# A change to a kernel

A Trainium2 kernel in Tile for eight cores. Each change is traced through the code before it is run; then its result is given, and at the end why.

## The inputs

From the reference program:

~~~python
kernel_name = 'mk_sandwich_d1_jaxref_r8_87afa9'
~~~

The reference program's inputs, by name, type and shape, before any split over the cores:

~~~text
L0_attn_x: bfloat16 [8, 1024, 128]
L0_attn_Wq: bfloat16 [128, 512]
L0_attn_Wk: bfloat16 [128, 512]
L0_attn_Wv: bfloat16 [128, 512]
L0_attn_Wa: bfloat16 [128, 512]
L0_attn_ba: bfloat16 [512]
L0_attn_Wo: bfloat16 [512, 128]
L0_attn_gamma: bfloat16 [128]
L0_attn_beta: bfloat16 [128]
L0_ffn_gate_w: bfloat16 [8, 128]
L0_ffn_w_gate: bfloat16 [8, 128, 176]
L0_ffn_w_up: bfloat16 [8, 128, 176]
L0_ffn_w_down: bfloat16 [8, 176, 128]
L0_ffn_sw_gate: bfloat16 [128, 352]
L0_ffn_sw_up: bfloat16 [128, 352]
L0_ffn_sw_down: bfloat16 [352, 128]
~~~

## The kernel

This version passes the check below.

~~~python
from contextlib import ExitStack
import concourse.bass as bass
import concourse.tile as tile
from concourse import mybir
BF = mybir.dt.bfloat16
F32 = mybir.dt.float32
FH = mybir.dt.float16
ALU = mybir.AluOpType
ACT = mybir.ActivationFunctionType
AX = mybir.AxisListType
PE = mybir.EngineType.PE
T = 1024
D = 128
DH = 64
NC = 8
E = 8
LN_EPS = 1e-5
GROUP = [list(range(8))]
ROWS = [128, 128, 96] + [128] * 8 + [112] * 4
def input_shard_spec():
    return {"L0_attn_x": (("core_a", "core_b", "hbm"), None, None)}
def kernel(tc, ins, outs):
    nc = tc.nc
    out = outs[0]
    V, S, G, P = nc.vector, nc.scalar, nc.gpsimd, nc.tensor
    def bc(ap, shape):
        return ap.broadcast_to(shape)
    with (
        tc.sbuf_pool(name="const", bufs=1) as cst,
        tc.sbuf_pool(name="work", bufs=1) as wk,
        tc.psum_pool(name="ps", bufs=1) as ps,
        ExitStack() as stack,
    ):
        wide = [stack.enter_context(tc.psum_pool(name="wide", bufs=1))]
        def big(name, dtype=F32, shape=None):
            return wide[0].tile(shape or [128, 1024], dtype, name=name, tag="big", bufs=3)
        def single(name, tag, dtype=F32, shape=None):
            return wide[0].tile(shape or [128, 512], dtype, name=name, tag=tag, bufs=3)
        def small(name, dtype=F32, shape=None):
            return ps.tile(shape or [128, 512], dtype, name=name, tag="small", bufs=2)
        x = cst.tile([128, NC, D], BF, name="x")
        gam = cst.tile([128, 1], BF, name="gam")
        bet = cst.tile([128, 1], BF, name="bet")
        wz = cst.tile([128, 512], BF, name="wz")
        bap = cst.tile([128, 512], BF, name="bap")
        ws = {n: cst.tile([128, 512], BF, name=n) for n in ("Wa", "Wk", "Wq", "Wv")}
        wo = cst.tile([128, 4, 128], BF, name="wo")
        gw = cst.tile([E, D], BF, name="gw")
        wg = cst.tile([128, 15, 128], BF, name="wg")
        wu = cst.tile([128, 15, 128], BF, name="wu")
        wd = cst.tile([128, 15, 128], BF, name="wd")
        def load_inputs():
            V.memset(wz[:], 0.0)
            V.memset(bap[:], 0.0)
            xsrc = ins["L0_attn_x"][0, :, :].rearrange("(h p c) d -> p h c d", h=2, p=128)
            nc.sync.dma_start(out=x[:, 0:4, :], in_=xsrc[:, 0, :, :])
            nc.scalar.dma_start(out=x[:, 4:8, :], in_=xsrc[:, 1, :, :])
            nc.sync.dma_start(out=gam[:], in_=ins["L0_attn_gamma"][:].unsqueeze(1))
            nc.sync.dma_start(out=bet[:], in_=ins["L0_attn_beta"][:].unsqueeze(1))
            nc.sync.dma_start(out=ws["Wa"][:], in_=ins["L0_attn_Wa"][:, :])
            nc.sync.dma_start(out=bap[0:1, :], in_=ins["L0_attn_ba"][:].unsqueeze(0))
            for n in ("Wk", "Wq", "Wv"):
                nc.sync.dma_start(out=ws[n][:], in_=ins["L0_attn_" + n][:, :])
            nc.sync.dma_start(out=wo[:], in_=ins["L0_attn_Wo"][:, :].rearrange("(h p) d -> p h d", p=128))
            nc.sync.dma_start(out=gw[:], in_=ins["L0_ffn_gate_w"][:, :])
        def load_ffn():
            for w, sn, en in ((wg, "sw_gate", "w_gate"), (wu, "sw_up", "w_up")):
                s_ = ins["L0_ffn_" + sn]
                e_ = ins["L0_ffn_" + en].rearrange("e d f -> d e f")
                nc.sync.dma_start(out=w[:, 0:2, :], in_=s_[:, 0:256].rearrange("d (a f) -> d a f", a=2))
                nc.sync.dma_start(out=w[:, 2, 0:96], in_=s_[:, 256:352])
                nc.sync.dma_start(out=w[:, 3:11, :], in_=e_[:, :, 0:128])
                lo = ins["L0_ffn_" + en].rearrange("(q b) d f -> d b q f", b=2)
                nc.sync.dma_start(out=w[:, 11:15, 0:48], in_=lo[:, 0, :, 128:176])
                nc.sync.dma_start(out=w[:, 11:15, 64:112], in_=lo[:, 1, :, 128:176])
            sd = ins["L0_ffn_sw_down"]
            ed = ins["L0_ffn_w_down"].rearrange("e f d -> f e d")
            nc.sync.dma_start(out=wd[:, 0:2, :], in_=sd[0:256, :].rearrange("(a f) d -> f a d", a=2))
            nc.sync.dma_start(out=wd[0:96, 2, :], in_=sd[256:352, :])
            nc.sync.dma_start(out=wd[:, 3:11, :], in_=ed[0:128, :, :])
            ld = ins["L0_ffn_w_down"].rearrange("(q b) f d -> f b q d", b=2)
            nc.sync.dma_start(out=wd[0:48, 11:15, :], in_=ld[128:176, 0, :, :])
            nc.sync.dma_start(out=wd[64:112, 11:15, :], in_=ld[128:176, 1, :, :])
        ident = cst.tile([128, 128], BF, name="ident")
        idh = cst.tile([128, 128], FH, name="idh")
        nidh = cst.tile([128, 128], FH, name="nidh")
        tri = cst.tile([128, 128], BF, name="tri")
        trc = cst.tile([128, 128], BF, name="trc")
        row0 = cst.tile([128, 128], BF, name="row0")
        ones2 = cst.tile([128, 2], BF, name="ones2")
        mhalf = cst.tile([128, 8], F32, name="mhalf")
        epsc = cst.tile([128, 1], F32, name="epsc")
        gamf = cst.tile([128, 1], F32, name="gamf")
        betf = cst.tile([128, 1], F32, name="betf")
        def constants():
            G.memset(ident[:], 0.0)
            G.affine_select(out=ident[:], in_=ident[:], compare_op=ALU.not_equal, fill=1.0, base=0,
                            pattern=[[-1, 128]], channel_multiplier=1)
            G.memset(tri[:], 1.0)
            G.affine_select(out=tri[:], in_=tri[:], compare_op=ALU.is_ge, fill=0.0, base=0,
                            pattern=[[1, 128]], channel_multiplier=-1)
            V.memset(mhalf[:], -0.5)
            V.memset(ones2[:], 0.0)
            V.memset(ones2[0:64, 0:1], 1.0)
            V.memset(ones2[64:128, 1:2], 1.0)
            V.memset(row0[:], 0.0)
            V.memset(row0[0:1, :], 1.0)
            V.memset(epsc[:], LN_EPS)
            V.tensor_copy(idh[:], ident[:])
            V.tensor_scalar(out=nidh[:], in0=ident[:], scalar1=-0.5, scalar2=None, op0=ALU.mult)
        def late_constants():
            V.tensor_copy(trc[:], tri[:])
            V.tensor_scalar(out=trc[0:64, :], in0=tri[0:64, :], scalar1=-1.0, scalar2=None, op0=ALU.add)
            G.memset(wg[:, 11:15, 48:64], 0.0)
            G.memset(wu[:, 11:15, 48:64], 0.0)
            G.memset(wd[32:64, 11:15, :], 0.0)
            G.memset(wd[96:128, 2, :], 0.0)
            G.memset(wd[96:128, 11:15, :], 0.0)
        st = wk.tile([128, NC, 6], F32, name="st")
        mv = wk.tile([128, NC, 2], F32, name="mv")
        ve = wk.tile([128, 2, NC], F32, name="ve")
        rs = wk.tile([128, 2, NC], F32, name="rs")
        nb = wk.tile([128, NC], F32, name="nb")
        xc = wk.tile([128, NC, D], F32, name="xc")
        z = wk.tile([128, NC, D], FH, name="z")
        xa = wk.tile([128, NC, D], FH, name="xa")
        xnT = wk.tile([128, T], FH, name="xnT")
        sp = wk.tile([128, NC, 512], BF, name="sp")
        nrm = wk.tile([128, NC, 8], F32, name="nrm")
        lnr = wk.tile([128, NC, 8], FH, name="lnr")
        Sb = wk.tile([128, 4, DH, NC - 1], FH, name="Sb")
        oT = wk.tile([128, 4, T], FH, name="oT")
        ss = wk.tile([128, 3, NC], F32, name="ss")
        rr = wk.tile([128, 3, NC], F32, name="rr")
        x1c = wk.tile([128, NC, D], F32, name="x1c")
        x1 = wk.tile([128, NC, D], F32, name="x1")
        hb = wk.tile([128, NC, D], FH, name="hb")
        hT = wk.tile([128, T], FH, name="hT")
        junk = wk.tile([128, 128], F32, name="junk")
        cw = wk.tile([128, NC, E], BF, name="cw")
        cT = wk.tile([E, T], BF, name="cT")
        cd = nc.dram_tensor("cdram", [E, T], BF)
        cb = wk.tile([128, E, T], BF, name="cb")
        woc = cst.tile([128, 4, 128], FH, name="woc")
        wdc = cst.tile([128, 15, 128], BF, name="wdc")
        gwT = cst.tile([128, E], BF, name="gwT")
        res = [wk.tile([128, 4, D], BF, name=f"res{h}") for h in range(2)]
        allr = [wk.tile([128, 8, 4, D], BF, name=f"allr{h}") for h in range(2)]
        def ln_stats(j):
            for c in (2 * j, 2 * j + 1):
                V.bn_stats(out=st[:, c, :], in_=x[:, c, :])
        def ln_rs(j):
            sl = slice(2 * j, 2 * j + 2)
            for c in (2 * j, 2 * j + 1):
                V.bn_aggr(out=mv[:, c, :], in_=st[:, c, :])
            V.tensor_scalar(out=ve[:, 0, sl], in0=mv[:, sl, 1], scalar1=1.0 + LN_EPS, scalar2=LN_EPS * LN_EPS,
                            op0=ALU.mult, op1=ALU.add)
            G.tensor_tensor(out=rs[:, 0, sl], in0=ve[:, 0, sl], in1=mhalf[:, 0:2], op=ALU.pow)
        def ln_nb(j):
            sl = slice(2 * j, 2 * j + 2)
            V.scalar_tensor_tensor(out=nb[:, sl], in0=mv[:, sl, 0], scalar=-1.0, in1=rs[:, 0, sl], op0=ALU.mult, op1=ALU.mult)
        def ln_z(c, on_act):
            if on_act:
                S.activation(out=z[:, c, :], in_=x[:, c, :], func=ACT.Identity, scale=rs[:, 0, c:c + 1], bias=nb[:, c:c + 1])
            else:
                V.tensor_scalar(out=z[:, c, :], in0=x[:, c, :], scalar1=mv[:, c, 0:1], scalar2=rs[:, 0, c:c + 1],
                                op0=ALU.subtract, op1=ALU.mult)
        def ln_t(zp, c):
            P.transpose(zp[:, (c % 4) * 128:(c % 4 + 1) * 128], z[:, c, :], idh[:])
        def ln_evac(zp, h, j, on_act):
            o = xnT[:, h * 512:(h + 1) * 512].rearrange("d (p c) -> d c p", c=4)[:, 2 * j:2 * j + 2, :]
            i = zp[:, 256 * j:256 * j + 256].rearrange("d (c p) -> d c p", c=2)
            if on_act:
                S.activation(out=o, in_=i, func=ACT.Identity, scale=gamf[:], bias=betf[:])
            else:
                V.tensor_scalar(out=o, in0=i, scalar1=gamf[:], scalar2=betf[:], op0=ALU.mult, op1=ALU.add)
        def gates(c):
            ap_ = big("aps", shape=[128, 2, 512])
            for i in range(2):
                P.matmul(ap_[:, i, :], xnT[:, (c + i) * 128:(c + i + 1) * 128], ws["Wa"][:], start=True, stop=False)
                P.matmul(ap_[:, i, :], row0[:], bap[:], start=False, stop=True)
            S.activation(out=sp[:, c:c + 2, :], in_=ap_[:], func=ACT.Softplus, scale=-1.0)
        def proj(w, hp, name):
            t = big(name)
            for i in range(2):
                P.matmul(t[:, i * 512:(i + 1) * 512], ws[w][:, hp * 128:(hp + 1) * 128], xnT[:, i * 512:(i + 1) * 512],
                         start=True, stop=True)
            return t
        sq = [wk.tile([128, T], BF, name=f"sq{hp}", tag="sq", bufs=4) for hp in range(4)]
        def ksquare(hp, on_act):
            kp = proj("Wk", hp, "kn")
            if on_act:
                S.activation(out=sq[hp][:], in_=kp[:], func=ACT.Square)
            else:
                kc = wk.tile([128, T], BF, name="kc")
                V.tensor_copy(kc[:], kp[:])
                V.tensor_tensor(out=sq[hp][:], in0=kc[:], in1=kc[:], op=ALU.mult)
        nps = []
        def norm_sums(hp):
            if hp == 0:
                nps.append(small("nps")[:, 0:64].rearrange("p (c n) -> p c n", c=NC))
            for c in range(NC):
                P.matmul(nps[0][:, c, 2 * hp:2 * hp + 2], sq[hp][:, c * 128:(c + 1) * 128], ones2[:], start=True, stop=True,
                         skip_group_check=True)
        def norms():
            V.tensor_scalar(out=nrm[:], in0=nps[0], scalar1=1e-24, scalar2=None, op0=ALU.max)
            S.activation(out=lnr[:], in_=nrm[:], func=ACT.Ln)
        qt = [wk.tile([128, T], BF, name=f"qt{hp}") for hp in range(4)]
        kt = [wk.tile([128, T], BF, name=f"kt{hp}") for hp in range(4)]
        vv = [wk.tile([128, NC, 2, DH], FH, name=f"v{hp}") for hp in range(4)]
        Dg = wk.tile([128, 4, NC], F32, name="Dg")
        l1s, lbs, eqs, eks, kTs = {}, {}, {}, {}, {}
        def decay_sum(hp):
            l1s[hp] = big("l1")
            for c in range(NC):
                P.matmul(l1s[hp][:, c * 128:(c + 1) * 128], sp[:, c, hp * 128:(hp + 1) * 128], trc[:], start=(c % 4 == 0), stop=False,
                         skip_group_check=True)
        def norm_spread(hp, eng):
            lbs[hp] = wk.tile([128, NC, 2, DH], FH, name="lb", tag="sq", bufs=4)
            eng.tensor_copy(lbs[hp][:], bc(lnr[:, :, 2 * hp:2 * hp + 2].unsqueeze(3), [128, NC, 2, DH]))
        def decay_q(hp):
            eqs[hp] = wk.tile([128, T], F32, name="eq", bufs=2)
            S.activation(out=eqs[hp][:], in_=l1s[hp][:], func=ACT.Exp, scale=-1.0)
        def decay_acc(hp):
            for c in range(NC):
                P.matmul(l1s[hp][:, c * 128:(c + 1) * 128], lbs[hp][:, c, :, :], nidh[:], start=False, stop=True,
                         skip_group_check=True)
        def decay_k(hp):
            eks[hp] = wk.tile([128, T], F32, name="ek", bufs=2)
            S.activation(out=eks[hp][:], in_=l1s[hp][:], func=ACT.Exp)
        gps = []
        def chunk_decay_mm():
            gp = small("gp")[:, 0:32].rearrange("p (h c) -> p h c", h=4)
            gps.append(gp)
            for hp in range(4):
                hs = slice(hp * 128, (hp + 1) * 128)
                for c in range(NC):
                    P.matmul(gp[:, hp, c:c + 1], sp[:, c, hs], ones2[:, 0:1], start=True, stop=(c == 0), skip_group_check=True)
                    if c > 0:
                        P.matmul(gp[:, hp, c:c + 1], sp[:, c - 1, hs], ones2[:, 1:2], start=False, stop=True, skip_group_check=True)
        def chunk_decay():
            S.activation(out=Dg[:], in_=gps[0], func=ACT.Exp, scale=-1.0)
            G.memset(Dg[:, :, 0:1], 0.0)
        qps = {}
        def q_mm(hp):
            qps[hp] = proj("Wq", hp, "qp")
        def q_dve(hp):
            V.tensor_tensor(out=qt[hp][:], in0=qps[hp][:], in1=eqs[hp][:], op=ALU.mult)
        kps = {}
        def k_mm(hp):
            kps[hp] = proj("Wk", hp, "kp")
        def k_dve(hp):
            V.tensor_tensor(out=kt[hp][:], in0=kps[hp][:], in1=eks[hp][:], op=ALU.mult)
        def vproj(hp):
            hs = slice(hp * 128, (hp + 1) * 128)
            vp = big("vp", shape=[128, NC, 2, DH])
            for c in range(NC):
                P.matmul(vp[:, c, :, :], xnT[:, c * 128:(c + 1) * 128], ws["Wv"][:, hs], start=True, stop=True)
            S.activation(out=vv[hp][:], in_=vp[:], func=ACT.Copy)
        def ktrans(hp):
            tp = small("tp", BF, [128, NC, 128])
            for c in range(NC):
                P.transpose(tp[:, c, :], kt[hp][:, c * 128:(c + 1) * 128], ident[:])
            kTs[hp] = wk.tile([128, NC, 128], BF, name="ktT", bufs=2)
            S.activation(out=kTs[hp][:], in_=tp[:], func=ACT.Copy)
        Dbs = {}
        def spread_decay(hp):
            Dbs[hp] = wk.tile([128, DH, NC - 1], F32, name="Db", bufs=4)
            G.tensor_copy(Dbs[hp][:], bc(Dg[:, hp, 0:NC - 1].unsqueeze(1), [128, DH, NC - 1]))
        def states(hp):
            Db = Dbs[hp]
            up = small("up", shape=[128, DH, NC - 1])
            for c in range(NC - 1):
                for e in range(2):
                    P.matmul(up[64 * e:64 * e + 64, :, c], kTs[hp][:, c, 64 * e:64 * e + 64], vv[hp][:, c, e, :],
                             start=True, stop=True, skip_group_check=True)
            Sh = wk.tile([128, DH, NC - 1], F32, name="Sh", bufs=2)
            V.tensor_tensor_scan(out=Sh[:].rearrange("p i c -> p (i c)"), data0=Db[:].rearrange("p i c -> p (i c)"),
                                 data1=up[:].rearrange("p i c -> p (i c)"), initial=0.0, op0=ALU.mult, op1=ALU.add)
            for a, b in ((0, 3), (3, 7)):
                G.tensor_tensor(out=Sb[:, hp, :, a:b], in0=Sh[:, :, a:b],
                                in1=bc(Dg[:, hp, a + 1:b + 1].unsqueeze(1), [128, DH, b - a]), op=ALU.mult)
        Ats = {}
        def scores(hp, h, pool_mask=False):
            sc = big("sc", shape=[128, 2, 4, 128])
            for i in range(4):
                c = 4 * h + i
                for e in range(2):
                    P.matmul(sc[:, e, i, :], kt[hp][64 * e:64 * e + 64, c * 128:(c + 1) * 128],
                             qt[hp][64 * e:64 * e + 64, c * 128:(c + 1) * 128], start=True, stop=True)
            At = wk.tile([128, 2, 4, 128], FH, name="At", bufs=4)
            Ats[hp, h] = At
            a8, s8 = At[:].rearrange("p e c t -> p (e c) t"), sc[:].rearrange("p e c t -> p (e c) t")
            if pool_mask:
                Af = wk.tile([128, 8, 128], F32, name="Af")
                S.activation(out=Af[:], in_=s8, func=ACT.Copy)
                G.affine_select(out=a8, in_=Af[:], compare_op=ALU.is_ge, fill=0.0, base=0, pattern=[[0, 8], [1, 128]],
                                channel_multiplier=-1)
            else:
                V.tensor_tensor(out=a8, in0=s8, in1=bc(tri[:].unsqueeze(1), [128, 8, 128]), op=ALU.mult)
        def outputs(hp, h):
            op_, At = small("op", shape=[128, 4, 128]), Ats[hp, h]
            first = [True, True]
            for i in range(4):
                c = 4 * h + i
                for e in range(2):
                    P.matmul(op_[64 * e:64 * e + 64, i, :], vv[hp][:, c, e, :], At[:, e, i, :],
                             start=first[e], stop=(c == 0), skip_group_check=True)
                    first[e] = False
            for c in range(max(1, 4 * h), 4 * h + 4):
                for e in range(2):
                    P.matmul(op_[64 * e:64 * e + 64, c % 4, :], Sb[64 * e:64 * e + 64, hp, :, c - 1],
                             qt[hp][64 * e:64 * e + 64, c * 128:(c + 1) * 128],
                             start=False, stop=True, skip_group_check=True)
            S.activation(out=oT[:, hp, h * 512:(h + 1) * 512], in_=op_[:], func=ACT.Copy)
        wm = wk.tile([128, 19], F32, name="wm")
        def row_means(src, a, b, o):
            V.tensor_reduce(out=wm[:, o + a:o + b], in_=src[:, a:b, :], axis=AX.X, op=ALU.add)
        tsum = wk.tile([128, 11, 64], F32, name="tsum")
        def row_means_pool():
            G.tensor_tensor(out=tsum[:], in0=wd[:, 4:15, 0:64], in1=wd[:, 4:15, 64:128], op=ALU.add)
            w = 32
            while w > 1:
                G.tensor_tensor(out=tsum[:, :, 0:w], in0=tsum[:, :, 0:w], in1=tsum[:, :, w:2 * w], op=ALU.add)
                w //= 2
            G.tensor_tensor(out=wm[:, 8:19].unsqueeze(2), in0=tsum[:, :, 0:1], in1=tsum[:, :, 1:2], op=ALU.add)
        def center(dst, src, a, b, o):
            G.tensor_scalar(out=wm[:, o + a:o + b], in0=wm[:, o + a:o + b], scalar1=1.0 / D, scalar2=None, op0=ALU.mult)
            G.tensor_tensor(out=dst[:, a:b, :], in0=src[:, a:b, :], in1=bc(wm[:, o + a:o + b].unsqueeze(2), [128, b - a, 128]),
                            op=ALU.subtract)
        def residuals():
            G.tensor_scalar(out=ve[:, 1, :], in0=mv[:, :, 1], scalar1=LN_EPS, scalar2=None, op0=ALU.add)
            G.tensor_tensor(out=rs[:, 1, :], in0=ve[:, 1, :], in1=mhalf[:], op=ALU.pow)
            G.tensor_tensor(out=xc[:], in0=x[:], in1=bc(mv[:, :, 0:1], [128, NC, D]), op=ALU.subtract)
            G.tensor_tensor(out=xa[:], in0=xc[:], in1=bc(rs[:, 1, :].unsqueeze(2), [128, NC, D]), op=ALU.mult)
        def rsq(k, h):
            sl = slice(4 * h, 4 * h + 4)
            if k < 2 and h == 0:
                S.activation(out=ss[:, k, sl], in_=ss[:, k, sl], func=ACT.Ln, bias=epsc[:])
                S.activation(out=rr[:, k, sl], in_=ss[:, k, sl], func=ACT.Exp, scale=-0.5)
            else:
                G.tensor_scalar(out=ss[:, k, sl], in0=ss[:, k, sl], scalar1=LN_EPS, scalar2=None, op0=ALU.add)
                G.tensor_tensor(out=rr[:, k, sl], in0=ss[:, k, sl], in1=mhalf[:, 0:4], op=ALU.pow)
        def mean_sq(k, c, src):
            S.activation(out=junk[:], in_=src, func=ACT.Square, scale=float(D) ** -0.5, accum_out=ss[:, k, c:c + 1])
        rps, ms = {}, {}
        def mid_wo(h, hps):
            if 0 in hps:
                rps[h] = small("rp", shape=[128, 4, 128])
                for i in range(4):
                    P.matmul(rps[h][:, i, :], idh[:], xa[:, 4 * h + i, :], start=(i == 0), stop=False, skip_group_check=True)
            for hp in hps:
                for i in range(4):
                    P.matmul(rps[h][:, i, :], oT[:, hp, h * 512 + i:(h + 1) * 512:4], woc[:, hp, :], start=False, stop=(hp == 3),
                             skip_group_check=True)
        def mid_ss1(h):
            for i in range(4):
                mean_sq(0, 4 * h + i, rps[h][:, i, :])
            rsq(0, h)
        def mid_x1(h):
            for i in range(4):
                c = 4 * h + i
                V.scalar_tensor_tensor(out=x1c[:, c, :], in0=rps[h][:, i, :], scalar=rr[:, 0, c:c + 1], in1=xc[:, c, :],
                                       op0=ALU.mult, op1=ALU.add)
                mean_sq(1, c, x1c[:, c, :])
            rsq(1, h)
        def mid_h(h):
            sl = slice(4 * h, 4 * h + 4)
            hp_ = small("hp", FH, [128, 512])
            for i in range(4):
                c = 4 * h + i
                V.tensor_scalar(out=hb[:, c, :], in0=x1c[:, c, :], scalar1=rr[:, 1, c:c + 1], scalar2=None, op0=ALU.mult)
                P.transpose(hp_[:, i * 128:(i + 1) * 128], hb[:, c, :], idh[:])
            V.tensor_copy(hT[:, h * 512:(h + 1) * 512], hp_[:])
            G.tensor_tensor(out=x1[:, sl, :], in0=x1c[:, sl, :], in1=bc(mv[:, sl, 0:1], [128, 4, D]), op=ALU.add)
        def mid_logits(h):
            ms[h] = small("lp")
            lp = ms[h][:, 0:32].rearrange("p (c e) -> p c e", c=4)
            for i in range(4):
                P.matmul(lp[:, i, :], hT[:, h * 512 + i * 128:h * 512 + (i + 1) * 128], gwT[:], start=True, stop=True,
                         skip_group_check=True)
        def mid_route(h):
            sl = slice(4 * h, 4 * h + 4)
            lp = ms[h][:, 0:32].rearrange("p (c e) -> p c e", c=4)
            m8 = wk.tile([128, 4, 8], F32, name=f"m8_{h}")
            for i in range(4):
                V.max(out=m8[:, i, :], in_=lp[:, i, :])
            sm = wk.tile([128, 4, 1], F32, name=f"sm{h}")
            u = wk.tile([128, 4, E], F32, name=f"u{h}")
            mk = wk.tile([128, 4, E], F32, name=f"mk{h}")
            V.tensor_tensor(out=sm[:], in0=m8[:, :, 0:1], in1=m8[:, :, 1:2], op=ALU.add)
            V.scalar_tensor_tensor(out=u[:], in0=lp, scalar=-2.0, in1=bc(sm[:], [128, 4, E]), op0=ALU.mult, op1=ALU.add)
            V.tensor_tensor(out=mk[:], in0=lp, in1=bc(m8[:, :, 1:2], [128, 4, E]), op=ALU.is_ge)
            S.activation(out=u[:], in_=u[:], func=ACT.Tanh, scale=-0.5)
            V.tensor_scalar(out=mk[:], in0=mk[:], scalar1=1.25, scalar2=None, op0=ALU.mult)
            V.scalar_tensor_tensor(out=cw[:, sl, :], in0=u[:], scalar=1.0, in1=mk[:], op0=ALU.add, op1=ALU.mult)
        def spread_cw(h, e):
            t = single("cbp", ("g", "u")[e % 2], shape=[128, 4, 128])
            for i in range(4):
                P.matmul(t[:, i, :], bc(cw[:, 4 * h + i, e:e + 1], [128, 128]), ident[:], start=True, stop=True)
            S.activation(out=cb[:, e, h * 512:(h + 1) * 512].rearrange("p (i t) -> p i t", i=4), in_=t[:], func=ACT.Copy)
        def mid_cast(h):
            ts = slice(h * 512, (h + 1) * 512)
            cp = ms[h][0:E, 128:384].bitcast(BF)
            for i in range(4):
                P.transpose(cp[:, i * 128:(i + 1) * 128], cw[:, 4 * h + i, :], ident[:])
            V.tensor_copy(cT[:, ts], cp)
            nc.sync.dma_start(out=cd[:, ts], in_=cT[:, ts])
            for q in range(2):
                nc.sync.dma_start(out=cb[:, 4 * q:4 * q + 4, ts],
                                  in_=cd[4 * q:4 * q + 4, ts].unsqueeze(0).broadcast_to([128, 4, 512]))
        yps, xes, hhs = {}, {}, {}
        def ffn_begin(h):
            yps[h] = small("yp", shape=[128, 4, 128])
            xes[h] = wk.tile([128, E, 512], BF, name="xe", bufs=2)
        def scale_x(h, e, eng):
            ts = slice(h * 512, (h + 1) * 512)
            eng.tensor_tensor(out=xes[h][:, e, :], in0=hT[:, ts], in1=cb[:, e, ts], op=ALU.mult)
        def ffn_up(h, f):
            ts = slice(h * 512, (h + 1) * 512)
            n = ROWS[f]
            sg = wk.tile([128, 512], BF, name="sg", bufs=3)
            hh = wk.tile([128, 512], BF, name="hh", bufs=4)
            g = single("g", "g")
            P.matmul(g[0:n, :], wg[:, f, 0:n], hT[:, ts], start=True, stop=True)
            S.activation(out=sg[0:n, :], in_=g[0:n, :], func=ACT.Silu)
            u = single("u", "u")
            if f < 3:
                P.matmul(u[0:n, :], wu[:, f, 0:n], hT[:, ts], start=True, stop=True)
            elif f < 11:
                P.matmul(u[0:n, :], wu[:, f, 0:n], xes[h][:, f - 3, :], start=True, stop=True)
            else:
                e = 2 * (f - 11)
                P.matmul(u[0:64, :], wu[:, f, 0:64], xes[h][:, e, :], start=True, stop=True)
                P.matmul(u[64:112, :], wu[:, f, 64:112], xes[h][:, e + 1, :], start=True, stop=True)
            V.tensor_tensor(out=hh[0:n, :], in0=u[0:n, :], in1=sg[0:n, :], op=ALU.mult)
            hhs[h, f] = hh
        def ffn_down(h, f):
            n = ROWS[f]
            for i in range(4):
                P.matmul(yps[h][:, i, :], hhs[h, f][0:n, i * 128:(i + 1) * 128], wdc[0:n, f, :],
                         start=(f == 0 and i == 0), stop=(f == 14), skip_group_check=True)
        def ffn_ss(h, i):
            mean_sq(2, 4 * h + i, yps[h][:, i, :])
        def ffn_res(h, i):
            c = 4 * h + i
            V.scalar_tensor_tensor(out=res[h][:, i, :], in0=yps[h][:, i, :], scalar=rr[:, 2, c:c + 1], in1=x1[:, c, :],
                                   op0=ALU.mult, op1=ALU.add)
        with tc.manual_schedule():
            load_inputs()
            S.preload_act_table_set("softplus")
            constants()
            wps = big("wps")
            def warm(n):
                for _ in range(n):
                    P.matmul(wps[:, 0:512], wz[:, 0:128], wz[:], start=True, stop=True)
            warm(9)
            zp0 = small("zp", FH, [128, 512])
            zp1 = small("zp", FH, [128, 512])
            ln_stats(0)
            ln_rs(0)
            ln_stats(1)
            ln_rs(1)
            ln_z(0, False)
            ln_z(1, False)
            ln_t(zp0, 0)
            ln_t(zp0, 1)
            V.tensor_copy(gamf[:], gam[:])
            V.tensor_copy(betf[:], bet[:])
            ln_evac(zp0, 0, 0, True)
            warm(2)
            ln_stats(2)
            ln_z(2, False)
            ln_z(3, False)
            ln_t(zp0, 2)
            ln_t(zp0, 3)
            ln_rs(2)
            ln_evac(zp0, 0, 1, False)
            warm(3)
            ln_stats(3)
            ln_rs(3)
            gates(0)
            ln_z(4, False)
            ln_z(5, False)
            ln_t(zp1, 4)
            ln_t(zp1, 5)
            gates(2)
            ln_z(6, False)
            ln_z(7, False)
            ln_t(zp1, 6)
            ln_t(zp1, 7)
            ln_evac(zp1, 1, 0, False)
            ln_evac(zp1, 1, 1, False)
            warm(3)
            late_constants()
            residuals()
            load_ffn()
            gates(4)
            ksquare(0, False)
            gates(6)
            ksquare(1, True)
            ksquare(2, True)
            ksquare(3, False)
            norm_sums(0)
            norm_sums(1)
            S.preload_act_table_set("natural_log_exp_and_others")
            q_mm(0)
            decay_sum(0)
            norm_sums(2)
            norm_sums(3)
            norms()
            chunk_decay_mm()
            decay_q(0)
            norm_spread(0, V)
            for hp in range(1, 4):
                norm_spread(hp, G)
            k_mm(0)
            decay_acc(0)
            q_dve(0)
            decay_k(0)
            vproj(0)
            row_means(wo, 0, 4, 0)
            chunk_decay()
            for hp in range(4):
                spread_decay(hp)
            decay_sum(1)
            decay_q(1)
            k_dve(0)
            q_mm(1)
            q_dve(1)
            gt = small("gt", BF, [128, E])
            P.transpose(gt[:], gw[:], ident[0:E, 0:E])
            V.tensor_copy(gwT[:], gt[:])
            for i in range(1, 5):
                ktrans(i - 1)
                scores(i - 1, 0)
                if i < 4:
                    decay_acc(i)
                    decay_k(i)
                    vproj(i)
                states(i - 1)
                if i < 4:
                    k_mm(i)
                    k_dve(i)
                if i < 3:
                    decay_sum(i + 1)
                    decay_q(i + 1)
                if i >= 2:
                    outputs(i - 2, 0)
                if i < 3:
                    q_mm(i + 1)
                    q_dve(i + 1)
                if i == 1:
                    row_means(wd, 0, 4, 4)
                    row_means_pool()
                if i == 2:
                    center(woc, wo, 0, 4, 0)
                    center(wdc, wd, 0, 5, 4)
                if i == 3:
                    center(wdc, wd, 5, 11, 4)
            scores(0, 1)
            scores(1, 1)
            mid_wo(0, [0, 1, 2])
            scores(2, 1)
            outputs(3, 0)
            mid_wo(0, [3])
            mid_ss1(0)
            outputs(0, 1)
            scores(3, 1)
            outputs(1, 1)
            mid_x1(0)
            S.preload_act_table_set("silu_and_others")
            outputs(2, 1)
            mid_h(0)
            mid_logits(0)
            outputs(3, 1)
            mid_wo(1, [0, 1, 2, 3])
            stack.close()
            wide[0] = stack.enter_context(tc.psum_pool(name="ffn", bufs=1))
            ffn_begin(0)
            ffn_begin(1)
            ffn_up(0, 0)
            mid_route(0)
            ffn_up(0, 1)
            mid_ss1(1)
            for e in range(4):
                spread_cw(0, e)
                scale_x(0, e, V)
            ffn_up(0, 2)
            mid_x1(1)
            for e in range(4, E):
                spread_cw(0, e)
            ffn_down(0, 0)
            ffn_down(0, 1)
            center(wdc, wd, 11, 15, 4)
            mid_h(1)
            mid_logits(1)
            scale_x(0, 4, V)
            scale_x(0, 5, G)
            ffn_up(0, 3)
            mid_route(1)
            ffn_up(0, 4)
            ffn_down(0, 2)
            mid_cast(1)
            tiles = [(h, f) for h in range(2) for f in range(15)]
            sc_q = [(0, e, G) for e in range(6, E)] + [(1, e, G) for e in range(E)]
            for n in range(3, len(tiles)):
                if n + 2 < len(tiles):
                    ffn_up(*tiles[n + 2])
                if sc_q:
                    scale_x(*sc_q.pop(0))
                ffn_down(*tiles[n])
                if 16 <= n < 20:
                    ffn_ss(0, n - 16)
                if n == 19:
                    rsq(2, 0)
                if 21 <= n < 25:
                    ffn_res(0, n - 21)
            for i in range(4):
                ffn_ss(1, i)
            rsq(2, 1)
            for i in range(4):
                ffn_res(1, i)
        with tc.collective(replica_groups=GROUP, shared_outs=[a[:] for a in allr], sems=2) as cc:
            for h in range(2):
                inc = cc.remote_dma_broadcast_einops(allr[h][:], res[h][:], remote_sem=cc.sems[h], repeat="R p c d -> S p R c d")
                cc.wait_inc(cc.sems[h], inc, acquire=[allr[h][:]])
        for h in range(2):
            for q in range(2):
                (nc.sync, nc.scalar)[q].dma_start(
                    out=out[4 * q:4 * q + 4, h * 512:(h + 1) * 512, :].rearrange("r (p c) d -> p r c d", c=4),
                    in_=allr[h][:, 4 * q:4 * q + 4, :, :])
~~~

## The check

Each version is built for the chip and then run in the instruction-level simulator with its race detector on. The run must end, and the outputs must be finite and agree with the reference within bounds. A version can fail by a data race, a semaphore race, a deadlock, NaN or inf, wrong values, a read of memory that it has not written, or a refusal by the build. The simulator fills memory that was never written with NaN and refuses most reads of bytes that still belong to an earlier tile. Tile gives a tile its slot at its first write; tiles of one tag take their slots in the order in which the code first writes them, while other ready work may be reordered; a deadlock over slots is found when the kernel is built.

## Change 1, to the kernel above

~~~diff
--- before.py
+++ after.py
@@ -379,6 +379,7 @@
             for i in range(4):
                 P.matmul(lp[:, i, :], hT[:, h * 512 + i * 128:h * 512 + (i + 1) * 128], gwT[:], start=True, stop=True,
                          skip_group_check=True)
+        us, mks = {}, {}
         def mid_route(h):
             sl = slice(4 * h, 4 * h + 4)
             lp = ms[h][:, 0:32].rearrange("p (c e) -> p c e", c=4)
@@ -392,13 +393,22 @@
             V.scalar_tensor_tensor(out=u[:], in0=lp, scalar=-2.0, in1=bc(sm[:], [128, 4, E]), op0=ALU.mult, op1=ALU.add)
             V.tensor_tensor(out=mk[:], in0=lp, in1=bc(m8[:, :, 1:2], [128, 4, E]), op=ALU.is_ge)
             S.activation(out=u[:], in_=u[:], func=ACT.Tanh, scale=-0.5)
+            us[h], mks[h] = u, mk
+        def mid_route2(h):
+            sl = slice(4 * h, 4 * h + 4)
+            u, mk = us[h], mks[h]
             V.tensor_scalar(out=mk[:], in0=mk[:], scalar1=1.25, scalar2=None, op0=ALU.mult)
             V.scalar_tensor_tensor(out=cw[:, sl, :], in0=u[:], scalar=1.0, in1=mk[:], op0=ALU.add, op1=ALU.mult)
         def spread_cw(h, e):
             t = single("cbp", ("g", "u")[e % 2], shape=[128, 4, 128])
             for i in range(4):
                 P.matmul(t[:, i, :], bc(cw[:, 4 * h + i, e:e + 1], [128, 128]), ident[:], start=True, stop=True)
+            return t
+        def copy_cw(h, e, t):
             S.activation(out=cb[:, e, h * 512:(h + 1) * 512].rearrange("p (i t) -> p i t", i=4), in_=t[:], func=ACT.Copy)
+        def scale_x_direct(h, e, t):
+            V.tensor_tensor(out=xes[h][:, e, :].rearrange("p (i t) -> p i t", i=4),
+                            in0=hT[:, h * 512:(h + 1) * 512].rearrange("p (i t) -> p i t", i=4), in1=t[:], op=ALU.mult)
         def mid_cast(h):
             ts = slice(h * 512, (h + 1) * 512)
             cp = ms[h][0:E, 128:384].bitcast(BF)
@@ -450,10 +460,10 @@
             load_inputs()
             S.preload_act_table_set("softplus")
             constants()
-            wps = big("wps")
+            sink = big("sink")
             def warm(n):
                 for _ in range(n):
-                    P.matmul(wps[:, 0:512], wz[:, 0:128], wz[:], start=True, stop=True)
+                    P.matmul(sink[:, 0:512], wz[:, 0:128], wz[:], start=True, stop=True)
             warm(9)
             zp0 = small("zp", FH, [128, 512])
             zp1 = small("zp", FH, [128, 512])
@@ -514,9 +524,9 @@
             norm_spread(0, V)
             for hp in range(1, 4):
                 norm_spread(hp, G)
-            k_mm(0)
             decay_acc(0)
             q_dve(0)
+            k_mm(0)
             decay_k(0)
             vproj(0)
             row_means(wo, 0, 4, 0)
@@ -534,6 +544,8 @@
             for i in range(1, 5):
                 ktrans(i - 1)
                 scores(i - 1, 0)
+                if i == 4:
+                    mid_wo(0, [0, 1])
                 if i < 4:
                     decay_acc(i)
                     decay_k(i)
@@ -557,59 +569,78 @@
                     center(woc, wo, 0, 4, 0)
                     center(wdc, wd, 0, 5, 4)
                 if i == 3:
-                    center(wdc, wd, 5, 11, 4)
+                    center(wdc, wd, 5, 15, 4)
+            sink = big("sink")
             scores(0, 1)
             scores(1, 1)
-            mid_wo(0, [0, 1, 2])
+            warm(1)
+            outputs(3, 0)
+            mid_wo(0, [2, 3])
+            mid_ss1(0)
             scores(2, 1)
-            outputs(3, 0)
-            mid_wo(0, [3])
-            mid_ss1(0)
             outputs(0, 1)
+            warm(3)
+            mid_x1(0)
             scores(3, 1)
             outputs(1, 1)
-            mid_x1(0)
             S.preload_act_table_set("silu_and_others")
-            outputs(2, 1)
+            warm(3)
             mid_h(0)
             mid_logits(0)
-            outputs(3, 1)
-            mid_wo(1, [0, 1, 2, 3])
+            mid_route(0)
             stack.close()
             wide[0] = stack.enter_context(tc.psum_pool(name="ffn", bufs=1))
             ffn_begin(0)
             ffn_begin(1)
             ffn_up(0, 0)
-            mid_route(0)
+            mid_route2(0)
+            outputs(2, 1)
             ffn_up(0, 1)
+            for e in range(2):
+                t = spread_cw(0, e)
+                scale_x_direct(0, e, t)
+            outputs(3, 1)
+            ts_ = [spread_cw(0, 2), spread_cw(0, 3)]
+            for e in (2, 3):
+                copy_cw(0, e, ts_[e - 2])
+            ffn_up(0, 2)
+            mid_wo(1, [0, 1, 2, 3])
+            ffn_down(0, 0)
+            scale_x(0, 2, V)
+            scale_x(0, 3, G)
+            ffn_up(0, 3)
             mid_ss1(1)
-            for e in range(4):
-                spread_cw(0, e)
-                scale_x(0, e, V)
-            ffn_up(0, 2)
+            ts_ = [spread_cw(0, 4), spread_cw(0, 5)]
+            for e in (4, 5):
+                copy_cw(0, e, ts_[e - 4])
+            ffn_down(0, 1)
+            ffn_up(0, 4)
+            scale_x(0, 4, V)
+            ffn_down(0, 2)
             mid_x1(1)
-            for e in range(4, E):
-                spread_cw(0, e)
-            ffn_down(0, 0)
-            ffn_down(0, 1)
-            center(wdc, wd, 11, 15, 4)
-            mid_h(1)
-            mid_logits(1)
-            scale_x(0, 4, V)
+            ts_ = [spread_cw(0, 6), spread_cw(0, 7)]
+            for e in (6, 7):
+                copy_cw(0, e, ts_[e - 6])
             scale_x(0, 5, G)
-            ffn_up(0, 3)
-            mid_route(1)
-            ffn_up(0, 4)
-            ffn_down(0, 2)
-            mid_cast(1)
+            def mid_h1():
+                mid_h(1)
+                mid_logits(1)
+            def route1():
+                mid_route2(1)
+                mid_cast(1)
+            hooks = {4: mid_h1, 5: lambda: mid_route(1), 6: route1}
             tiles = [(h, f) for h in range(2) for f in range(15)]
-            sc_q = [(0, e, G) for e in range(6, E)] + [(1, e, G) for e in range(E)]
+            sc_q = {3: (0, 6, G), 4: (0, 7, G)}
+            for e in range(E):
+                sc_q[11 + e] = (1, e, G)
             for n in range(3, len(tiles)):
                 if n + 2 < len(tiles):
                     ffn_up(*tiles[n + 2])
-                if sc_q:
-                    scale_x(*sc_q.pop(0))
+                if n in sc_q:
+                    scale_x(*sc_q[n])
                 ffn_down(*tiles[n])
+                if n in hooks:
+                    hooks[n]()
                 if 16 <= n < 20:
                     ffn_ss(0, n - 16)
                 if n == 19:
~~~

### Trace

1. Hunks in order.
- `mid_route` is split. `us`, `mks` carry `u{h}` and `mk{h}` into `mid_route2`, which writes `cw`.
- `spread_cw` returns its PSUM tile. `copy_cw` writes `cb`, and `scale_x_direct` writes `xes[h][:, e, :]` from PSUM.
- `wps` becomes `sink` (tag `big`), read by `warm` through the closure.
- `k_mm(0)` moves below `decay_acc(0)` and `q_dve(0)` (tag `big`).
- `mid_wo(0, [0, 1])` enters trip i=4 (tag `small`).
- `center(wdc, wd, 5, 15, 4)` absorbs the 11..15 call.
- The tail is reordered: a second `sink`, `outputs(2, 1)` and `outputs(3, 1)` after `stack.close()`, and half-1 routing in `hooks` at n=4, 5, 6. `sc_q` becomes a dict.

2. PSUM layout. Tag `small` has two one-bank slots. `wide` holds three two-bank `big` slots, and `ffn` later holds three `g` and three `u` banks. Each phase needs 2 + 6 = 8 banks, as many as a partition has. No pool or buffer count changes.

3. `mid_route` split. Does `mid_route2` read anything unwritten? `us[h], mks[h] = u, mk` is set after `u` received the Tanh and `mk` the comparison. Half 0 runs `mid_route(0)` before `mid_route2(0)`; half 1 runs them at n=5 and n=6. The tile names carry h, so no slot is shared. `lp` is read only in `mid_route`, so its bank is free after that, except for `mid_cast(1)`, which still writes into `ms[1]`. Closed.

4. `sink`. `warm` looks up `sink` when called, so `warm(1)` after `scores(1, 1)` writes the second tile. The first tile's last use is the `warm(3)` before `late_constants()`. The second is first written after sc(0,1) and sc(1,1), filling the third slot. sc(2,1) and sc(3,1) reuse the slots of sc(0,1) and sc(1,1), whose reader is the mask multiply on V, issued earlier. The last `warm(3)` stands before `stack.close()`. Is it ever read unwritten? Nothing reads it. Closed.

5. `k_mm(0)` move. The order of `big` is now qp0, l1_0, kp0, vp0, l1_1: the same sequence, with kp0 after `decay_acc(0)`, which writes the existing l1_0. vp0 needs qp0's slot, freed by `q_dve(0)`. That needs `eqs[0]` from `decay_q(0)`, issued before. l1_1 needs l1_0's slot, freed by `decay_k(0)`. kp0 stays until `k_dve(0)`, which precedes the next claim, qp1. No cycle.

6. `mid_wo(0, [0, 1])` at i=4. It reads `oT[:, 0]` and `oT[:, 1]` for half 0, written by `outputs(0, 0)` at i=2 and `outputs(1, 0)` at i=3. `woc` is written by `center(woc, wo, 0, 4, 0)` at i=2, and `xa` by `residuals()`. All are earlier.
The `small` sequence becomes tp3, rp0, up3, op(2,0), op(3,0). rp0 keeps one slot until `mid_x1(0)`. Can the rest live in the other? up3 waits for the S copy of tp3, op(2,0) for the scan of up3, and op(3,0) for the copy of op(2,0). Each reader is issued before the next claimant. Yes.
Accumulation: only rp0's i=0 identity matmul has `start=True`. The Trainium skill's PSUM page says that clears bits over that bank alone, and rp0 owns its bank, so the interleaved groups in other banks cannot disturb it. `mid_wo(0, [2, 3])` follows `outputs(3, 0)` and stops at hp=3. Closed.

7. `center(wdc, wd, 5, 15, 4)`. It scales `wm[:, 9:19]`. `row_means_pool()` wrote `wm[:, 8:19]` at i=1, and the (0, 5) call scaled 4..9. Each column is scaled once, and slots 5..14 of `wdc` are all written. Closed.

8. `At` has four slots. At(0,1) through At(3,1) need outputs(0,0) through outputs(3,0). `outputs(3, 0)` precedes `scores(3, 1)`. At(2,1) and At(3,1) stay live past the close, but they lie in `wk`, and nothing claims an `At` after them. Closed.

9. Activation tables. `mid_x1(0)` uses Ln and Exp through `rsq(1, 0)` and stands before the `silu_and_others` preload. The Tanh of `mid_route(0)` stands after it, as did the earlier Tanh. Half 1 takes the pow branch on G. Closed.

10. `small` across the close: rp0, op(0,1), op(1,1), hp0, lp0, op(2,1), op(3,1), rp1, yp0, hp1, lp1, yp1. `ffn_begin` calls `tile()` early, but the slot is given at the first write.
- op(2,1) and op(3,1) can use the slots of hp0 and lp0, whose last readers (the hT copy, `mid_route(0)`) are issued before.
- rp1 and yp0 take the two op slots after their S copies.
- yp0 holds one until `ffn_res` at n=24.
- hp1 at n=4 needs rp1's slot. `mid_x1(1)`, its last reader, is before the loop.
- lp1 takes hp1's slot after the hT copy that its matmuls need anyway.
- lp1 ends at n=6 with the `cT` copy, and yp1 is first written at n=15.
No slot cycle.

11. `g` order: f0, f1, c0, c2, f2, f3, c4, f4, c6, f5. c2 needs f0's slot (Silu issued); f2 needs f1's; f3 needs c0's, freed by `scale_x_direct(0, 0, t)`; c4 needs c2's, freed by `copy_cw(0, 2, ...)`. `u` runs likewise with c1, c3, c5, c7. Each pair such as `ts_ = [spread_cw(0, 2), spread_cw(0, 3)]` takes one `g` and one `u`, so both can be pending. Closed.

12. `scale_x_direct`: `hT` is fp16 in SBUF, `t` fp32 in PSUM, the output bf16 in SBUF, all viewed [128, 4, 128]. VectorE may take one PSUM tensor input, and there is exactly one. The values equal the `cb` route, since `cw` is already bf16 and the identity matmul reproduces it.

13. Coverage of `xes[0]`: e=0,1 direct; 2,3,4,5 before the loop; 6 at n=3; 7 at n=4. `cb` for half 0, e=0,1 is never written. Does anything read it? `scale_x(0, ...)` is called only with e=2..7. Readers: `ffn_up(0, 3)` uses e=0, `ffn_up(0, 4)` e=1, n=3 issues f=5 with e=2, n=7 f=9 with e=6, n=8 f=10 with e=7. All follow their writes.
Half 1: e is scaled at n=11+e and used first at n=16+e (f=e+3). At n=18, e=7 is scaled for n=23. `cb` half 1 comes from `mid_cast(1)` at n=6, and `hT` half 1 from n=4, before (1,0) at n=13. Closed.

14. `hh` has four slots: up 0, 1, 2, down 0, up 3, down 1, up 4, down 2, then up n+2, down n. At most three are live, so four suffice. `mid_ss1(1)` follows `mid_wo(1, ...)`, and G's `rsq(0, 1)` precedes `mid_x1(1)`. Closed.

15. Weighing. The moves keep every producer before its consumer, and tile dependencies cover the engines. The riskiest new access is `outputs(2, 1)` after `ffn_begin`, competing for `small`. It closes because yp0 is first written at `ffn_down(0, 0)`, after `mid_wo(1, [0, 1, 2, 3])`. The next is the unwritten `cb` for e=0,1, closed by `scale_x_direct(0, e, t)`. The forecast is a pass.

Verdict before the run: it passes the check (chance of passing: 90 in 100).

### Result

The version passed the check.

## Why change 1 passed

A near version read memory that it had not written, or went out of bounds:

~~~text
concourse.bass_interp.WorkerFailure: Worker process crashed during simulation: 1 (exit code 1), 2 (exit code 1), 3 (exit code 1), 4 (exit code 1), 5 (exit code 1), 6 (exit code 1), 7 (exit code 1), 8 (exit code 1)
Worker 1 raised RuntimeError: Attempt to read data for sbuf tensor cb_154 (id: 53) accessed memory that's uninitialized
(The other workers' errors are in this exception's `raised`, and on stderr.)
~~~

From that version to this one:

~~~diff
--- before.py
+++ after.py
@@ -631,10 +631,12 @@
             hooks = {4: mid_h1, 5: lambda: mid_route(1), 6: route1}
             tiles = [(h, f) for h in range(2) for f in range(15)]
-            sc_q = [(0, e, G) for e in range(6, E)] + [(1, e, G) for e in range(E)]
+            sc_q = {3: (0, 6, G), 4: (0, 7, G)}
+            for e in range(E):
+                sc_q[11 + e] = (1, e, G)
             for n in range(3, len(tiles)):
                 if n + 2 < len(tiles):
                     ffn_up(*tiles[n + 2])
-                if sc_q:
-                    scale_x(*sc_q.pop(0))
+                if n in sc_q:
+                    scale_x(*sc_q[n])
                 ffn_down(*tiles[n])
                 if n in hooks:
~~~

The riskiest place is the half-1 scaling on G. The change moves `mid_cast(1)`, which stood before the loop, into `hooks` at n=6, while `scale_x` for half 1 reads `cb[:, e, ts]` inside the same loop. Half 1 of `cb` has no other writer: `copy_cw` is called only with h=0. The line that keeps it right is `sc_q[11 + e] = (1, e, G)`. The earliest half-1 scaling is then at n=11, after the hook at n=6, and expert e is first used at n=16+e.

The near version popped one entry per trip: `(0, 6, G)` at n=3, `(0, 7, G)` at n=4, `(1, 0, G)` at n=5 and `(1, 1, G)` at n=6. Within a trip `scale_x` precedes `hooks[n]()`, so both half-1 reads were written before the DMAs that fill that half. Its message names uninitialized `cb_154` but not the instruction; the differing lines move only the half-1 scalings, and `(0, 6, G)` and `(0, 7, G)` keep their trips, so the refused read is one of these two. `hT` for half 1 was already written by the n=4 hook.

The deciding rule is the check's refusal of reads of unwritten memory, shown by the message. In the kernel before the change the list was safe because `mid_cast(1)` came before the loop.

On a chip. No chip run of this version is shown, and a pass in the simulator leaves that open.

The trace in hindsight. The forecast was right. Step 13 decided it: half 1 is "scaled at n=11+e and used first at n=16+e", with `cb` filled by `mid_cast(1)` at n=6. Recounting gives the same: e=0 is scaled at n=11 and used at n=16, e=7 at n=18 and n=23. Step 15 ranked `outputs(2, 1)` after `ffn_begin` as riskiest and the unwritten e=0,1 of half 0 of `cb` next; the near version broke at half 1, which step 13 had closed. The pass agrees with the closures of the `small` and `g`/`u` slot orders in steps 10 and 11. No step rested on left-out lines.

To carry over. When a producer moves from before a loop into a hook at trip n, list the trip of each consumer in that loop, and where both share a trip check which stands first in the body.
